# A change to a kernel

A Trainium2 kernel in Tile. Each change is traced through the code before it is run; then its result is given, and at the end why.

## The inputs

From the reference program:

~~~python
kernel_name = 'mk_macaron_d1_jaxref_r4_16e6c2'
_drawn_inputs = setup_inputs
def setup_inputs(seed: int=0):
    np.random.seed(seed)
    _w = jnp.asarray
    def _L0_attn_setup():
        import jax, jax.numpy as jnp
        import numpy as np
        B, T, C = (4, 1024, 256)
        H = 16
        LS = 64
        EPS = 1e-06
        def rmsnorm(x, w):
            xf = x.astype(jnp.float32)
            y = xf * jax.lax.rsqrt(jnp.mean(xf * xf, axis=-1, keepdims=True) + EPS)
            return y.astype(x.dtype) * w
        key = jax.random.key(seed)
        k1, k2, k3 = jax.random.split(key, 3)
        x = jax.random.normal(k1, (B, T, C), dtype=jnp.float32)
        w_qkv = jax.random.normal(k2, (C, 3 * C), dtype=jnp.float32) * (1.0 / np.sqrt(C))
        ln_w = jnp.ones((C,), dtype=jnp.float32)
        w_proj = jax.random.normal(k3, (C, C), dtype=jnp.float32) * (1.0 / np.sqrt(C))
        return {'x': x, 'w_qkv': w_qkv, 'ln_w': ln_w, 'w_proj': w_proj}
    _L0_attn_in = _L0_attn_setup()
    def _L0_ffn_setup():
        import jax, jax.numpy as jnp
        import numpy as np
        B, S, H = (4, 512, 256)
        E, K = (8, 2)
        I_R, I_S = (4 * H, 8 * H)
        CAP_FACTOR = 1.25
        SCALE = 1.0
        key = jax.random.key(seed)
        ks = jax.random.split(key, 9)
        std = 0.02
        return {'x': jax.random.normal(ks[0], (B, S, H), jnp.float32), 'router_w': std * jax.random.normal(ks[1], (E, H), jnp.float32), 'rg': std * jax.random.normal(ks[2], (E, H, I_R), jnp.float32), 'ru': std * jax.random.normal(ks[3], (E, H, I_R), jnp.float32), 'rd': std * jax.random.normal(ks[4], (E, I_R, H), jnp.float32), 'sg': std * jax.random.normal(ks[5], (H, I_S), jnp.float32), 'su': std * jax.random.normal(ks[6], (H, I_S), jnp.float32), 'sd': std * jax.random.normal(ks[7], (I_S, H), jnp.float32)}
    _L0_ffn_in = _L0_ffn_setup()
    _d = {'L0_attn_x': _L0_attn_in['x'], 'L0_attn_w_qkv': _L0_attn_in['w_qkv'], 'L0_attn_ln_w': _L0_attn_in['ln_w'], 'L0_attn_w_proj': _L0_attn_in['w_proj'], 'L0_ffn_router_w': _L0_ffn_in['router_w'], 'L0_ffn_rg': _L0_ffn_in['rg'], 'L0_ffn_ru': _L0_ffn_in['ru'], 'L0_ffn_rd': _L0_ffn_in['rd'], 'L0_ffn_sg': _L0_ffn_in['sg'], 'L0_ffn_su': _L0_ffn_in['su'], 'L0_ffn_sd': _L0_ffn_in['sd']}
    _x0 = _d['L0_attn_x']
    _d['L0_attn_x'] = jax.random.normal(jax.random.fold_in(jax.random.key(seed), 1), (2, 2048, 256), dtype=_x0.dtype)
    del _x0
    return _d
def setup_inputs(seed=0):
    import zlib
    import numpy as np
    out = dict(_drawn_inputs(seed))
    spreads = {'L0_attn_ln_w': (1.0, 0.2)}
    factors = {'L0_ffn_router_w': 3.758, 'L0_ffn_rg': 3.293, 'L0_ffn_ru': 3.254, 'L0_ffn_rd': 3.248}
    for name, (base, spread) in spreads.items():
        noise = np.random.default_rng([zlib.crc32(name.encode()), seed]).standard_normal(out[name].shape)
        drawn = base * np.exp(spread * noise) if base else spread * noise
        out[name] = jnp.asarray(drawn.astype(out[name].dtype))
    for name, factor in factors.items():
        out[name] = (out[name] * factor).astype(out[name].dtype)
    return out
~~~

## The kernel

This version passes the check below.

~~~python
from contextlib import ExitStack, nullcontext
import concourse.bass as bass
import concourse.tile as tile
from concourse import mybir
from concourse._compat import with_exitstack
from concourse.masks import make_identity
F32 = mybir.dt.float32
F32R = mybir.dt.float32r
F16 = mybir.dt.float16
BF16 = mybir.dt.bfloat16
I32 = mybir.dt.int32
U32 = mybir.dt.uint32
AF = mybir.ActivationFunctionType
ALU = mybir.AluOpType
AX = mybir.AxisListType
PSUM = bass.MemoryType.PSUM
DRAM = bass.MemoryType.DRAM
P = 128
H = 256
T = 4096
XW = 260
RT = 10
NB = 8
BT = 512
E = 8
CAP = 640
IR = 1024
IS = 2048
LN_EPS = 1e-5
RMS_EPS = 1.1920929e-07
SUBS = ((0, 384), (384, 256))
TERMS = ((0, 0), (0, 1), (1, 0))
class Ring:
    def __init__(self, pool):
        self.x = [pool.tile([P, 2, RT * P], F32R, name=f"ring{i}") for i in range(2)]
        self.pos = 4
        self.segs = []
    def take(self, n, align=1):
        p = -(-self.pos // align) * align
        self.pos = p + n
        seg = {"p": p, "n": n, "free": False}
        self.segs.append(seg)
        return seg
    def may(self, seg, t):
        q = seg["p"] + t % seg["n"] - RT
        return all(s["free"] for s in self.segs if s is not seg and s["p"] <= q < s["p"] + s["n"])
    def col(self, seg, t):
        return (seg["p"] + t % seg["n"]) % RT * P
    def runs(self, seg, t, nt):
        out = []
        while nt:
            c = self.col(seg, t)
            n = min(nt, RT - c // P)
            out.append((c, n))
            t, nt = t + n, nt - n
        return out
class Net:
    def __init__(self, ctx, tc):
        self.tc = tc
        self.nc = nc = tc.nc
        pool = lambda name, bufs, **k: ctx.enter_context(tc.tile_pool(name=name, bufs=bufs, **k))
        self.cst = pool("cst", 1)
        self.wsh = pool("wsh", 1)
        self.tok = pool("tok", 6)
        self.ring = Ring(pool("xt", 1))
        self.sm = pool("sm", 2)
        self.dr = pool("dr", 1, space=DRAM)
        self.ps_gu = pool("ps_gu", 3, space=PSUM)
        self.pend = None
        self.anchor = None
        c = self.cst
        self.ident = c.tile([P, P], F32, name="ident")
        make_identity(nc, self.ident)
        self.tri = c.tile([P, P], BF16, name="tri")
        nc.gpsimd.memset(self.tri, 1.0)
        nc.gpsimd.affine_select(
            out=self.tri, in_=self.tri, pattern=[[1, P]], compare_op=ALU.is_gt,
            fill=0.0, base=0, channel_multiplier=-1)
        self.ones = c.tile([P, P], BF16, name="ones")
        nc.gpsimd.memset(self.ones, 1.0)
        self.iota8 = c.tile([P, E], F32, name="iota8")
        for e in range(E):
            nc.gpsimd.memset(self.iota8[:, e:e + 1], float(e))
        self.mhalf = c.tile([P, 8], F32, name="mhalf")
        nc.gpsimd.memset(self.mhalf, -0.5)
        self.e1 = c.tile([P, 4], F32, name="e1")
        nc.gpsimd.memset(self.e1, 2.718281828459045)
        tk = c.tile([P, 32], I32, name="tk")
        nc.gpsimd.iota(tk, pattern=[[P, 32]], base=0, channel_multiplier=1)
        self.tokid = c.tile([P, 32], F32, name="tokid")
        nc.vector.tensor_copy(self.tokid, tk)
    def phase(self, name, ntok, nout, nx=1):
        ctx = ExitStack()
        tc = self.tc
        pool = lambda n, bufs, **k: ctx.enter_context(
            tc.tile_pool(name=f"{name}_{n}", bufs=bufs, reuse_waits="tile", **k))
        self.ntok = ntok
        self.hp = pool("hp", 2)
        self.xs = pool("xs", nx)
        self.raw = pool("raw", 2)
        self.at = pool("at", 1)
        self.ps_out = pool("po", nout, space=PSUM)
        self.ps_m = pool("pm", 5 - nout, space=PSUM)
        ctx.callback(lambda: self.defer(None))
        return ctx
    def m1(self, shape, dt, name):
        return self.ps_m.tile(shape, dt, name=name, tag="m")
    def defer(self, f):
        p, self.pend = self.pend, f
        if p is not None:
            p()
    def split(self, hi, lo, src, eng="act"):
        nc = self.nc
        if eng == "act":
            nc.scalar.copy(hi, src)
        else:
            nc.vector.tensor_copy(hi, src)
        nc.vector.tensor_tensor(out=lo, in0=src, in1=hi.bitcast(F32), op=ALU.subtract)
    def load_router(self, router_w):
        nc = self.nc
        r = self.raw.tile([E, H], F32, name="rtr", tag="raw2")
        nc.sync.dma_start(out=r, in_=router_w)
        self.rwt = self.cst.tile([P, 2, P], F32R, name="rwt")
        nc.vector.memset(self.rwt.bitcast(F32), 0.0)
        p = self.m1([P, 2, E], F32, "prt")
        for k in range(2):
            nc.tensor.transpose(p[:, k, :], r[:, k * P:(k + 1) * P], self.ident[:E, :E])
        self.split(self.rwt[:, :, 0:E], self.rwt[:, :, E:2 * E], p)
    def load_shared(self, sg, su, sd):
        nc = self.nc
        w = self.wsh
        self.sgu = w.tile([P, 16, 2, 2, 2, P], F32R, name="sgu")
        self.sdw = w.tile([P, 16, 2, H], F32R, name="sdw")
        for c in range(0, 16, 2):
            r = self.raw.tile([P, 2, 2, 2 * P], F32, name=f"rs{c}", tag="raw")
            for i, s in enumerate((sg, su)):
                nc.sync.dma_start(
                    out=r[:, i], in_=s[:, c * P:(c + 2) * P].rearrange("(k p) f -> p k f", p=P))
            for j in range(2):
                src = r[:, :, :, j * P:(j + 1) * P]
                self.split(self.sgu[:, c + j, 0], self.sgu[:, c + j, 1], src)
            r2 = self.raw.tile([P, 2, H], F32, name=f"rd{c}", tag="raw2")
            nc.sync.dma_start(out=r2, in_=sd[c * P:(c + 2) * P].rearrange("(k p) f -> p k f", p=P))
            self.split(self.sdw[:, c:c + 2, 0], self.sdw[:, c:c + 2, 1], r2)
    def stats(self, x, mv, rstd):
        nc = self.nc
        st = self.sm.tile([P, 6], F32, name="st")
        nc.vector.bn_stats(out=st, in_=x)
        nc.vector.bn_aggr(out=mv, in_=st)
        ve = self.sm.tile([P, 1], F32, name="ve")
        nc.vector.tensor_scalar_add(ve, mv[:, 1:2], LN_EPS)
        nc.gpsimd.tensor_tensor(out=rstd, in0=ve, in1=self.mhalf[:, :1], op=ALU.pow)
    def normalize(self, x, X, mv, rstd):
        self.nc.vector.tensor_scalar(
            out=X, in0=x, scalar1=mv[:, 0:1], scalar2=rstd, op0=ALU.subtract, op1=ALU.mult)
    def transpose_split(self, X, hi, lo):
        p = self.m1([P, 2, P], F32, "ptx")
        for k in range(2):
            self.nc.tensor.transpose(p[:, k, :], X[:, k * P:(k + 1) * P], self.ident)
        self.split(hi, lo, p)
    def to_ring(self, X, seg, t):
        c = self.ring.col(seg, t)
        self.transpose_split(X, *[x[:, :, c:c + P] for x in self.ring.x])
    def front_new(self):
        fb = {"X": [None] * 4, "n": 0}
        fb["mv"] = self.sm.tile([P, 4, 2], F32, name="mv")
        fb["rstd"] = self.sm.tile([P, 4], F32, name="rstd")
        return fb
    def route_init(self, n):
        nc = self.nc
        c = self.cst
        R = {"sc": False, "key": f"scatter{n}"}
        R["run"] = c.tile([P, E], BF16, name=f"run{n}")
        nc.gpsimd.memset(R["run"], 0.0)
        R["xg"] = self.dr.tile([E * CAP, XW], F32, name=f"xg{n}")
        R["acc"] = self.dr.tile([T, H], F32, name=f"acc{n}")
        return R
    def logits(self, fb, t0, nt):
        nc = self.nc
        p = self.m1([P, nt, 2 * E], F32, "pl")
        if nt == 1:
            (c, _), = self.ring.runs(fb["seg"], t0, 1)
            for k in range(2):
                for a in range(2):
                    nc.tensor.matmul(
                        p[:, 0, :], lhsT=self.ring.x[a][:, k, c:c + P], rhs=self.rwt[:, k, 0:2 * E],
                        start=(k == 0 and a == 0), stop=(k == 1 and a == 1))
        else:
            pl = self.m1([P, nt * P], F32, "plt")
            n = 0
            for c, m in self.ring.runs(fb["seg"], t0, nt):
                for k in range(2):
                    for a in range(2):
                        nc.tensor.matmul(
                            pl[:, n:n + m * P], lhsT=self.rwt[:, k, :], rhs=self.ring.x[a][:, k, c:c + m * P],
                            start=(k == 0 and a == 0), stop=(k == 1 and a == 1))
                n += m * P
            lt = self.xs.tile([2 * E, BT], F32, name="lt", bufs=1)[:, :n]
            nc.scalar.copy(lt, pl[:2 * E])
            for t in range(nt):
                nc.tensor.transpose(p[:, t, :], lt[:, t * P:(t + 1) * P], self.ident[:2 * E, :2 * E])
        if t0 == 0:
            fb["L"] = self.sm.tile([P, 4, E], F32, name="L")
        L = fb["L"][:, t0:t0 + nt, :]
        nc.vector.tensor_copy(L, p[:, :, 0:E])
        nc.vector.tensor_tensor(out=L, in0=L, in1=p[:, :, E:2 * E], op=ALU.add)
        yield
    def route(self, R, b, fb):
        nc = self.nc
        sm = self.sm
        mv, rstd = fb["mv"], fb["rstd"]
        js = slice(b * 4, b * 4 + 4)
        rs = sm.tile([P, 4], F32, name="rs")
        nc.vector.tensor_tensor(out=rs, in0=rstd, in1=rstd, op=ALU.mult)
        nc.vector.tensor_tensor(out=rs, in0=rs, in1=mv[:, :, 1], op=ALU.mult)
        nc.vector.tensor_scalar_add(rs, rs, RMS_EPS)
        nc.gpsimd.tensor_tensor(out=rs, in0=rs, in1=self.mhalf[:, :4], op=ALU.pow)
        yield
        L = fb["L"]
        nc.vector.tensor_tensor(out=L, in0=L, in1=rs.unsqueeze(2).to_broadcast([P, 4, E]), op=ALU.mult)
        mx = sm.tile([P, 4, E], F32, name="mx")
        ix = sm.tile([P, 4, E], U32, name="ix")
        for t in range(4):
            nc.vector.max(out=mx[:, t, :], in_=L[:, t, :])
            nc.vector.max_index(out=ix[:, t, :], in_max=mx[:, t, :], in_values=L[:, t, :])
        dl = sm.tile([P, 4], F32, name="dl")
        nc.vector.tensor_tensor(out=dl, in0=mx[:, :, 1], in1=mx[:, :, 0], op=ALU.subtract)
        nc.gpsimd.tensor_tensor(out=dl, in0=self.e1, in1=dl, op=ALU.pow)
        ef = sm.tile([P, 4, 2], F32, name="ef")
        nc.vector.tensor_copy(ef, ix[:, :, 0:2])
        yield
        oh = sm.tile([P, 4, 2, E], F32, name="oh")
        nc.vector.tensor_tensor(
            out=oh, in0=ef.unsqueeze(3).to_broadcast([P, 4, 2, E]),
            in1=self.iota8.unsqueeze(1).unsqueeze(1).to_broadcast([P, 4, 2, E]), op=ALU.is_equal)
        M = sm.tile([P, 4, E], BF16, name="M")
        nc.vector.tensor_tensor(out=M, in0=oh[:, :, 0, :], in1=oh[:, :, 1, :], op=ALU.add)
        C = sm.tile([P, 4, E], BF16, name="C")
        nc.vector.tensor_copy(C[:, 0, :], R["run"])
        for t in range(3):
            nc.vector.tensor_tensor(out=C[:, t + 1, :], in0=C[:, t, :], in1=M[:, t, :], op=ALU.add)
        nc.vector.tensor_tensor(out=R["run"], in0=C[:, 3, :], in1=M[:, 3, :], op=ALU.add)
        yield
        pp = self.m1([P, 4, E], F32, "pp")
        nc.tensor.matmul(pp, lhsT=self.tri, rhs=M, start=True, stop=False)
        nc.tensor.matmul(pp, lhsT=self.ones, rhs=C, start=False, stop=True)
        pk = sm.tile([P, 4, 2, E], F32, name="pk")
        nc.vector.tensor_tensor(
            out=pk, in0=oh, in1=pp.unsqueeze(2).to_broadcast([P, 4, 2, E]), op=ALU.mult)
        pos = sm.tile([P, 4, 2], F32, name="pos")
        nc.vector.tensor_reduce(out=pos, in_=pk, axis=AX.X, op=ALU.add)
        yield
        df = sm.tile([P, 4, 2], F32, name="df")
        nc.vector.scalar_tensor_tensor(
            out=df, in0=ef, scalar=float(CAP), in1=pos, op0=ALU.mult, op1=ALU.add)
        nc.vector.tensor_scalar(
            out=pos, in0=pos, scalar1=float(CAP), scalar2=8192.0, op0=ALU.is_ge, op1=ALU.mult)
        nc.vector.tensor_tensor(out=df, in0=df, in1=pos, op=ALU.add)
        di = sm.tile([P, 4, 2], I32, name="di")
        nc.vector.tensor_copy(di, df)
        w1 = sm.tile([P, 4], F32, name="w1")
        nc.vector.tensor_scalar_add(w1, dl, 1.0)
        nc.vector.reciprocal(w1, w1)
        nc.vector.tensor_scalar_mul(w1, w1, 0.5)
        nc.vector.tensor_tensor(out=dl, in0=dl, in1=w1, op=ALU.mult)
        nc.vector.tensor_tensor(out=w1, in0=w1, in1=dl, op=ALU.subtract)
        yield
        for t in range(4):
            with self.tc.issue_after(self.anchor.ins) if self.anchor else nullcontext():
                self.scatter(R, b, fb, t, di, w1, dl, ef)
            yield
    def scatter(self, R, b, fb, t, di, w1, dl, ef):
        nc = self.nc
        if True:
            X = fb["X"][t]
            for c, v in ((0, self.tokid[:, b * 4 + t:b * 4 + t + 1]), (1, w1[:, t:t + 1]), (2, dl[:, t:t + 1]),
                         (3, ef[:, t, 0:1])):
                nc.gpsimd.tensor_copy(X[:, H + c:H + c + 1], v)
            for k in range(2):
                i = nc.gpsimd.indirect_dma_start(
                    out=R["xg"][:, :],
                    out_offset=bass.IndirectOffsetOnAxis(ap=di[:, t, k:k + 1], axis=0),
                    in_=X, in_offset=None, bounds_check=E * CAP - 1, oob_is_err=False).ins
                if R["sc"]:
                    self.tc.declare_no_dep(i, group=R["key"], reason="each scatter writes rows of its own")
                R["sc"] = True
                self.tc.add_to_no_dep_group(R["key"], i)
    def gate_up(self, wc, runs, h, tanh=False):
        nc = self.nc
        n = sum(m for _, m in runs) * P
        ps = []
        for i in range(2):
            p = self.ps_gu.tile([P, n], F32, name="pgu", tag="gu")
            o = 0
            for c, m in runs:
                j = 0
                for k in range(2):
                    for (w, a) in TERMS:
                        nc.tensor.matmul(
                            p[:, o:o + m * P], lhsT=wc[:, w, i, k, :], rhs=self.ring.x[a][:, k, c:c + m * P],
                            start=(j == 0), stop=(j == 5))
                        j += 1
                o += m * P
            ps.append(p)
            if i == 0:
                s = self.hp.tile([P, BT], F32, name="sl", tag="sl")[:, :n]
                if tanh:
                    nc.scalar.activation(s, p, AF.Tanh, scale=0.5)
                    nc.vector.scalar_tensor_tensor(
                        out=s, in0=s, scalar=1.0, in1=p, op0=ALU.add, op1=ALU.mult)
                else:
                    nc.scalar.activation(s, p, AF.Silu)
                yield
        nc.vector.tensor_tensor(out=s, in0=s, in1=ps[1], op=ALU.mult)
        self.split(h[0], h[1], s)
        yield
    def down(self, outs, nt, h, wd, c, nch):
        nc = self.nc
        for t in range(nt):
            o = outs[t // 2][:, (t % 2) * H:(t % 2 + 1) * H]
            for j, (a, w) in enumerate(TERMS):
                nc.tensor.matmul(
                    o, lhsT=h[a][:, t * P:(t + 1) * P], rhs=wd[:, w, :],
                    start=(c == 0 and j == 0 and t % 2 == 0), stop=(c == nch - 1 and j == 2),
                    skip_group_check=True)
    def hbuf(self):
        hh = self.hp.tile([P, self.ntok], F32R, name="hh")
        hl = self.hp.tile([P, self.ntok], F32R, name="hl")
        return hh, hl
    def res_load(self, src, b):
        res = []
        for i in range(2):
            r = self.tok.tile([P, 2, H], F32, name="xr", bufs=2)
            self.nc.sync.dma_start(
                out=r, in_=src[b * BT + i * 2 * P:b * BT + (i + 1) * 2 * P].rearrange("(t p) f -> p t f", p=P))
            res.append(r)
        return res
    def shared(self, b, seg, src, dst, tanh=False, res=None):
        nc = self.nc
        outs = [self.ps_out.tile([P, BT], F32, name="po", tag="po") for _ in range(2)]
        for c in range(16):
            if c == 2 and res is None:
                res = self.res_load(src, b)
            h = self.hbuf()
            yield from self.gate_up(self.sgu[:, c], self.ring.runs(seg, 0, 4), h, tanh)
            def fin(c=c, h=h):
                self.down(outs, 4, h, self.sdw[:, c], c, 16)
                if c < 15:
                    return
                for i in range(2):
                    nc.vector.scalar_tensor_tensor(
                        out=res[i], in0=outs[i].rearrange("p (t f) -> p t f", f=H), scalar=0.25 if tanh else 0.5,
                        in1=res[i], op0=ALU.mult, op1=ALU.add)
                    nc.sync.dma_start(
                        out=dst[b * BT + i * 2 * P:b * BT + (i + 1) * 2 * P].rearrange("(t p) f -> p t f", p=P),
                        in_=res[i])
            self.defer(fin)
            yield
    def expert_load(self, R, e, hold):
        nc = self.nc
        xe = [None] * 5
        hold["id"] = self.sm.tile([P, 5], I32, name="eid")
        hold["w"] = self.sm.tile([P, 5], F32, name="ew")
        for t in range(7):
            if t < 5:
                xe[t] = self.tok.tile([P, XW], F32, name="y")
                nc.sync.dma_start(out=xe[t], in_=R["xg"][e * CAP + t * P:e * CAP + (t + 1) * P])
            if t == 1:
                hold["seg"] = self.ring.take(5, 5)
            if t >= 2:
                x = xe[t - 2]
                self.to_ring(x, hold["seg"], t - 2)
                w = hold["w"][:, t - 2:t - 1]
                nc.gpsimd.tensor_copy(hold["id"][:, t - 2:t - 1], x[:, H:H + 1])
                nc.vector.tensor_scalar(
                    out=w, in0=x[:, H + 3:H + 4], scalar1=float(e), scalar2=x[:, H + 1:H + 2],
                    op0=ALU.is_equal, op1=ALU.mult)
                nc.vector.tensor_tensor(out=w, in0=w, in1=x[:, H + 2:H + 3], op=ALU.add)
            yield
    def experts(self, R, rg, ru, rd, cur, after):
        nc = self.nc
        for e in range(E):
            seg, ids, wts = cur["seg"], cur["id"], cur["w"]
            outs = [self.ps_out.tile([P, BT], F32, name="po", tag="po") for _ in range(3)]
            cur = {}
            nxt = self.expert_load(R, e + 1, cur) if e < E - 1 else after()
            for c in range(8):
                r = self.raw.tile([P, 2, 2, P], F32, name="re", tag="raw")
                for i, s in enumerate((rg, ru)):
                    nc.sync.dma_start(
                        out=r[:, i], in_=s[e, :, c * P:(c + 1) * P].rearrange("(k p) f -> p k f", p=P))
                r2 = self.raw.tile([P, H], F32, name="re2", tag="raw2")
                nc.sync.dma_start(out=r2, in_=rd[e, c * P:(c + 1) * P])
                wc = self.raw.tile([P, 2, 2, 2, P], F32R, name="wc")
                self.split(wc[:, 0], wc[:, 1], r)
                wd = self.raw.tile([P, 2, H], F32R, name="wd")
                self.split(wd[:, 0], wd[:, 1], r2)
                h = self.hbuf()
                for t0, n in SUBS:
                    hs = [a[:, t0:t0 + n] for a in h]
                    for _ in self.gate_up(wc, self.ring.runs(seg, t0 // P, n // P), hs):
                        pass
                def fin(e=e, c=c, h=h, wd=wd, outs=outs, ids=ids, wts=wts):
                    self.down(outs, 5, h, wd, c, 8)
                    if c < 7:
                        return
                    key = R["key"], e
                    for t in range(5):
                        eo = self.raw.tile([P, H], F32, name="eo", bufs=4)
                        o = outs[t // 2][:, (t % 2) * H:(t % 2 + 1) * H]
                        if t % 2:
                            nc.scalar.activation(eo, o, AF.Copy, scale=wts[:, t:t + 1])
                        else:
                            nc.vector.tensor_scalar_mul(eo, o, wts[:, t:t + 1])
                        i = nc.gpsimd.indirect_dma_start(
                            out=R["acc"][:, :], out_offset=bass.IndirectOffsetOnAxis(ap=ids[:, t:t + 1], axis=0),
                            in_=eo, in_offset=None, bounds_check=T - 1, oob_is_err=False, compute_op=ALU.add).ins
                        if t:
                            self.tc.declare_no_dep(i, group=str(key), reason="an expert's tokens are distinct")
                        self.tc.add_to_no_dep_group(str(key), i)
                self.defer(fin)
                next(nxt, None)
            seg["free"] = True
            for _ in nxt:
                pass
    def attn_init(self, w_qkv, ln_w, w_proj):
        nc = self.nc
        a = self.at
        self.wqkv = a.tile([P, 2, 2, 3 * H], F32R, name="wqkv")
        self.wpr = a.tile([P, 2, 2, H], F32R, name="wpr")
        for k in range(2):
            for c0, n in ((0, 2 * H), (2 * H, H)):
                r = a.tile([P, 2 * H], F32, name="rq", tag="q32")[:, :n]
                nc.sync.dma_start(out=r, in_=w_qkv[k * P:(k + 1) * P, c0:c0 + n])
                self.split(self.wqkv[:, 0, k, c0:c0 + n], self.wqkv[:, 1, k, c0:c0 + n], r)
        wp = w_proj.rearrange("(j r c) f -> r j c f", r=2, c=16)
        for k in range(2):
            r = a.tile([P, H], F32, name="rp", tag="yy")
            for j in range(8):
                nc.sync.dma_start(out=r[j * 16:(j + 1) * 16], in_=wp[k, j])
            self.split(self.wpr[:, 0, k], self.wpr[:, 1, k], r)
        self.lnw = a.tile([P, H], F32, name="lnw")
        nc.sync.dma_start(out=self.lnw, in_=ln_w.unsqueeze(0).to_broadcast([P, H]))
        self.id16 = a.tile([P, P], F16, name="id16")
        nc.vector.tensor_copy(self.id16, self.ident)
        self.mask = a.tile([P, 64], F32, name="mask")
        m2 = a.tile([P, 64], F32, name="m2")
        for m, base in ((self.mask, 0), (m2, -64)):
            nc.gpsimd.memset(m, 0.0)
            nc.gpsimd.affine_select(
                out=m, in_=m, pattern=[[-1, 64]], compare_op=ALU.is_ge, fill=-3.0e38,
                base=base, channel_multiplier=1)
        nc.vector.tensor_copy(self.mask[64:P], m2[64:P])
        self.QS = a.tile([P, 8, 2, 2, 4, 16], F16, name="QS")
        nc.gpsimd.memset(self.QS, 0.0)
        self.V2 = []
        for i in range(2):
            v = a.tile([P, 2, 2, 8, 34], F16, name=f"V2{i}")
            nc.gpsimd.memset(v[:, :, 0, :, 32:33], 1.0)
            nc.gpsimd.memset(v[:, :, 1, :, 32:33], 0.0)
            self.V2.append(v)
    def attn_tile(self, R, j, x2, new_fb):
        nc = self.nc
        a = self.at
        y = self.tok.tile([P, H], F32, name="y")
        nc.sync.dma_start(out=y, in_=R["acc"][j * P:(j + 1) * P])
        yield
        yield
        mv = self.sm.tile([P, 2], F32, name="amv")
        rstd = self.sm.tile([P, 1], F32, name="arstd")
        self.stats(y, mv, rstd)
        yield
        X = a.tile([P, H], F32, name="Xa")
        self.normalize(y, X, mv, rstd)
        yield
        V2 = self.V2[j % 2]
        hi = a.tile([P, 2, P], F32R, name="axh")
        lo = a.tile([P, 2, P], F32R, name="axl")
        self.transpose_split(X, hi, lo)
        yield
        yield
        pqk = self.m1([P, 2, H], F32, "pqk")
        self.project(pqk.rearrange("p a b -> p (a b)"), hi, lo, self.wqkv[:, :, :, 0:2 * H])
        ss = self.sm.tile([P, 2], F32, name="ss")
        qk = a.tile([P, 2, H], F32, name="qk", tag="q32")
        for i in range(2):
            nc.scalar.activation(qk[:, i, :], pqk[:, i, :], AF.Square, accum_out=ss[:, i:i + 1])
        nc.vector.tensor_scalar(
            out=ss, in0=ss, scalar1=1.0 / H, scalar2=1e-6, op0=ALU.mult, op1=ALU.add)
        nc.gpsimd.tensor_tensor(out=ss, in0=ss, in1=self.mhalf[:, :2], op=ALU.pow)
        yield
        yield
        for i in range(2):
            nc.vector.scalar_tensor_tensor(
                out=qk[:, i, :], in0=pqk[:, i, :], scalar=ss[:, i:i + 1], in1=self.lnw,
                op0=ALU.mult, op1=ALU.mult)
        for i in range(2):
            if i == 0:
                for r in range(2):
                    src = qk[:, 0, :].rearrange("p (j r c) -> p j r c", r=2, c=16)[:, :, r, :]
                    src = src.unsqueeze(2).to_broadcast([P, 8, 2, 16])
                    s = self.QS[:, :, r, r]
                    nc.scalar.copy(s[:, :, 0:2, :], src)
                    self.anchor = nc.gpsimd.tensor_tensor(
                        out=s[:, :, 2:4, :], in0=src, in1=s[:, :, 0:2, :], op=ALU.subtract)
            else:
                s = a.tile([P, 16, 4, 16], F16, name="ks")
                src = qk[:, 1, :].rearrange("p (h c) -> p h c", c=16).unsqueeze(2).to_broadcast([P, 16, 2, 16])
                nc.scalar.copy(s[:, :, 0::2, :], src)
                self.anchor = nc.gpsimd.tensor_tensor(
                    out=s[:, :, 1::2, :], in0=src, in1=s[:, :, 0::2, :], op=ALU.subtract)
        QT = a.tile([P, 2, 16, 64], F16, name="QT")
        KT = a.tile([P, 8, P], F16, name="KT")
        for g in range(2):
            nc.sync.dma_start_transpose(
                out=QT[:, g], in_=self.QS[g * 64:(g + 1) * 64].rearrange("p j r s a c -> p (j r s a c)"))
        nc.sync.dma_start_transpose(out=KT, in_=s.rearrange("p h a c -> p (h a c)"))
        yield
        pv = self.m1([P, H], F32, "pv")
        self.project(pv, hi, lo, self.wqkv[:, :, :, 2 * H:])
        vs = a.tile([P, 2, H], F16, name="vs")
        nc.scalar.copy(vs[:, 0, :], pv)
        nc.vector.tensor_tensor(out=vs[:, 1, :], in0=pv, in1=vs[:, 0, :], op=ALU.subtract)
        yield
        S = a.tile([P, 16, 64], F32, name="S")
        for g in range(2):
            p = self.m1([P, 8, 64], F32, "psc")
            for jj in range(8):
                nc.tensor.matmul(
                    p[:, jj, :], lhsT=QT[:, g, 2 * jj:2 * jj + 2, :].rearrange("p r q -> p (r q)"),
                    rhs=KT[:, jj, g * 64:(g + 1) * 64], start=True, stop=True)
            nc.vector.tensor_tensor(
                out=S[:, g * 8:(g + 1) * 8, :], in0=p,
                in1=self.mask.unsqueeze(1).to_broadcast([P, 8, 64]), op=ALU.add)
            yield
        mx = self.sm.tile([P, 16], F32, name="amx")
        nc.vector.tensor_reduce(out=mx, in_=S, axis=AX.X, op=ALU.max)
        self.anchor = nc.gpsimd.tensor_tensor(
            out=S, in0=S, in1=mx.unsqueeze(2).to_broadcast([P, 16, 64]), op=ALU.subtract)
        for g in range(2):
            for d in range(2):
                nc.scalar.copy(
                    V2[d * 64:(d + 1) * 64, g, :, :, 0:32],
                    vs[g * 64:(g + 1) * 64].rearrange("p l (j c) -> p l j c", c=32))
        yield
        nc.scalar.activation(S, S, AF.Exp, scale=0.25)
        yield
        e16 = a.tile([P, 16, 2, 64], F16, name="e16")
        nc.scalar.copy(e16[:, :, 0, :], S)
        self.anchor = nc.gpsimd.tensor_tensor(out=e16[:, :, 1, :], in0=S, in1=e16[:, :, 0, :], op=ALU.subtract)
        ET = a.tile([P, 16, P], F16, name="ET")
        nc.sync.dma_start_transpose(out=ET, in_=e16.rearrange("p h l k -> p (h l k)"))
        yield
        yield
        Y = a.tile([P, 2, 8, 16], F32, name="Y", tag="yy")
        for g in range(2):
            py = self.m1([P, 8, 33], F32, "py")
            for jj in range(8):
                for l in range(2):
                    nc.tensor.matmul(
                        py[:, jj, :], lhsT=ET[:, g * 8 + jj, :], rhs=V2[:, g, l, jj, 0:33], start=(l == 0), stop=(l == 1))
            rc = self.sm.tile([P, 8], F32, name="rc")
            nc.vector.reciprocal(rc, py[:, :, 32])
            for r in range(2):
                sl = slice(r * 64, (r + 1) * 64)
                nc.vector.tensor_tensor(
                    out=Y[sl, g], in0=py[sl, :, r * 16:(r + 1) * 16],
                    in1=rc[sl].unsqueeze(2).to_broadcast([64, 8, 16]), op=ALU.mult)
            yield
        p = self.m1([P, 2, 2, 64], F32, "pyt")
        for g in range(2):
            nc.tensor.transpose(
                p[:, g].rearrange("p r q -> p (r q)"), Y[:, g].rearrange("p j c -> p (j c)"), self.ident)
        yt = [a.tile([P, 2, P], F32R, name=f"yt{i}") for i in range(2)]
        self.split(*[t.rearrange("p r (g q) -> p r g q", q=64) for t in yt], p.rearrange("p g r q -> p r g q"))
        yield
        po = self.m1([P, H], F32, "pao")
        self.project(po, yt[0], yt[1], self.wpr)
        nc.vector.tensor_tensor(out=y, in0=po, in1=y, op=ALU.add)
        nc.sync.dma_start(out=x2[j * P:(j + 1) * P], in_=y)
        yield
        yield from self.front_steps(y, j % 4, new_fb)
    def project(self, ps, hi, lo, w):
        i = 0
        for k in range(2):
            for (x, v) in TERMS:
                self.nc.tensor.matmul(
                    ps, lhsT=(hi, lo)[x][:, k, :], rhs=w[:, v, k, :], start=(i == 0), stop=(i == 5))
                i += 1
    def front_steps(self, y, t, new_fb):
        fb = new_fb(t)
        self.stats(y, fb["mv"][:, t, :], fb["rstd"][:, t:t + 1])
        yield
        X = self.xs.tile([P, XW], F32, name="X")
        fb["X"][t] = X
        self.normalize(y, X[:, :H], fb["mv"][:, t, :], fb["rstd"][:, t:t + 1])
        yield
        while not self.ring.may(fb["seg"], t):
            yield "stall"
        self.to_ring(X, fb["seg"], t)
        fb["n"] += 1
        yield
    def load_tile(self, src, b, t):
        y = self.tok.tile([P, H], F32, name="y")
        self.nc.sync.dma_start(out=y, in_=src[b * BT + t * P:b * BT + (t + 1) * P])
        return y
    def block_front(self, src, b, fb):
        for t in range(4):
            y = self.load_tile(src, b, t)
            yield
            yield from self.front_steps(y, t, lambda t: fb)
class Tiles:
    def __init__(self, make, count, gap):
        self.make, self.count, self.gap = make, count, gap
        self.slot = 0
        self.live = []
        self.extra = []
        self.nxt = 0
    def done(self):
        return self.nxt == self.count and not self.live
    def steps(self):
        if self.slot == self.nxt * self.gap and self.nxt < self.count:
            self.live.append(self.make(self.nxt))
            self.nxt += 1
        for g in list(self.extra):
            r = next(g, "end")
            if r == "end":
                self.extra.remove(g)
            elif r != "stall":
                yield
        for g in list(self.live):
            r = next(g, "end")
            if r == "end":
                self.live.remove(g)
            elif r == "stall":
                return
            yield
        self.slot += 1
def run_slots(tiles, until):
    while not until():
        for _ in tiles.steps():
            pass
def drive(main, tiles, rate):
    credit = 0.0
    side = iter(())
    per = 1.0
    left = 0
    steps = []
    for _ in main:
        credit += 1.0
        for _ in range(2):
            if next(side, "end") == "end":
                break
        if credit >= rate:
            for _ in side:
                pass
            credit -= rate
            if not tiles.done():
                side = tiles.steps()
    for _ in side:
        pass
@with_exitstack
def macaron(ctx, tc, x, w_qkv, ln_w, w_proj, router_w, rg, ru, rd, sg, su, sd, out):
    nc = tc.nc
    x = x.rearrange("b s h -> (b s) h")
    out = out.rearrange("b s h -> (b s) h")
    n = Net(ctx, tc)
    R1 = n.route_init(0)
    R2 = n.route_init(1)
    R2["acc"] = out
    x2 = n.dr.tile([T, H], F32, name="x2")
    fbs = {}
    def new_fb(h, b):
        def get(t):
            if t == 0:
                fb = fbs[(h, b)] = n.front_new()
                if h == 1 and b > NA:
                    fb["seg"] = fbs[(1, NA)]["seg"]
                else:
                    fb["seg"] = n.ring.take(1 if h == 1 and b == NA else 4)
            return fbs[(h, b)]
        return get
    def tail(R, h, b, t):
        fb = fbs[(h, b)]
        if h == 1 and b >= NA:
            yield from n.logits(fb, t, 1)
        elif t == 3:
            yield from n.logits(fb, 0, 4)
        if t == 3:
            yield from n.route(R, b, fbs[(h, b)])
    def tile1(j):
        b, t = divmod(j, 4)
        y = n.load_tile(x, b, t)
        yield
        yield
        yield from n.front_steps(y, t, new_fb(1, b))
        yield from tail(R1, 1, b, t)
    def tile2(j):
        b, t = divmod(j, 4)
        yield from n.attn_tile(R1, j, x2, new_fb(2, b))
        yield from tail(R2, 2, b, t)
    def ready(h, b):
        return lambda: (h, b) in fbs and fbs[(h, b)]["n"] == 4
    def plain_front(src, b, key, align=1, seg=None):
        fb = fbs[key] = n.front_new()
        fb["seg"] = seg or n.ring.take(4, align)
        return n.block_front(src, b, fb)
    def all_shared(key, b, src, dst, **k):
        seg = fbs[key]["seg"]
        yield from n.shared(b, seg, src, dst, **k)
        seg["free"] = True
    def fill(R):
        for e in range(E):
            z = n.raw.tile([P, 5, XW], F32, name="zero")
            nc.gpsimd.memset(z, 0.0)
            nc.vector.tensor_scalar_add(z[:, :, H], n.tokid[:, 0:5], float(T + e * CAP))
            nc.sync.dma_start(out=R["xg"][e * CAP:(e + 1) * CAP].rearrange("(t p) f -> p t f", p=P), in_=z)
            yield
    with n.phase("a", BT, 2, 10):
        n.load_router(router_w)
        tiles = Tiles(tile1, 32, GAP_A)
        run_slots(tiles, ready(1, 0))
        n.load_shared(sg, su, sd)
        for _ in fill(R1):
            pass
        for b in range(NA):
            run_slots(tiles, ready(1, b))
            if b == 2:
                tiles.extra.append(fill(R2))
                for i in range(NA, NB):
                    nc.sync.dma_start(out=R1["acc"][i * BT:(i + 1) * BT], in_=x[i * BT:(i + 1) * BT])
            drive(all_shared((1, b), b, x, R1["acc"]), tiles, RATE_A)
        fbs[(1, NA)]["seg"]["free"] = True
        run_slots(tiles, tiles.done)
        cur = {}
        for _ in n.expert_load(R1, 0, cur):
            pass
    with n.phase("b", CAP, 3):
        n.experts(R1, rg, ru, rd, cur, lambda: plain_front(x, NA, (3, NA), 2))
    with n.phase("c", BT, 2, 6):
        n.attn_init(w_qkv, ln_w, w_proj)
        tiles = Tiles(tile2, 32, GAP_C)
        segs = [n.ring.take(4) for _ in range(NA + 1, NB)]
        for b in range(NA, NB):
            if b < NB - 1:
                nxt = plain_front(x, b + 1, (3, b + 1), seg=segs[b - NA])
            run_slots(tiles, ready(3, b))
            if b < NB - 1:
                tiles.extra.append(nxt)
            drive(all_shared((3, b), b, R1["acc"], R1["acc"], tanh=True), tiles, RATE_C)
        for b in range(8):
            run_slots(tiles, ready(2, b))
            drive(all_shared((2, b), b, x2, R2["acc"], tanh=True), tiles, RATE_C)
        run_slots(tiles, tiles.done)
        cur = {}
        for _ in n.expert_load(R2, 0, cur):
            pass
    with n.phase("d", CAP, 3):
        n.experts(R2, rg, ru, rd, cur, lambda: iter(()))
NA = 5
RATE_A = 1.3
GAP_A = 3
RATE_C = 2.2
GAP_C = 5
_INS = ['L0_attn_x', 'L0_attn_w_qkv', 'L0_attn_ln_w', 'L0_attn_w_proj', 'L0_ffn_router_w', 'L0_ffn_rg',
        'L0_ffn_ru', 'L0_ffn_rd', 'L0_ffn_sg', 'L0_ffn_su', 'L0_ffn_sd']
_OUTS = [((2, 2048, 256), 'float32')]
def kernel(**inputs):
    import numpy as _np
    import concourse.bacc as _bacc
    import concourse.tile as _tile
    from concourse import mybir as _mybir
    from concourse.bass_utils import run_bass_kernel_spmd as _run
    nc = _bacc.Bacc("TRN2", target_bir_lowering=False, num_devices=1)
    arrays, args = {}, []
    for name in _INS:
        a = _np.ascontiguousarray(inputs[name])
        arrays[f"in_{name}_dram"] = a
        args.append(nc.dram_tensor(f"in_{name}_dram", a.shape, _mybir.dt.from_np(a.dtype), kind="ExternalInput").ap())
    for i, (shape, dtype) in enumerate(_OUTS):
        dt = _mybir.dt.from_np(_np.dtype(dtype))
        args.append(nc.dram_tensor(f"out_{i}_dram", shape, dt, kind="ExternalOutput").ap())
    with _tile.TileContext(nc, schedule_with_timeline_sim=True) as tc:
        macaron(tc, *args)
    r = _run(nc, [arrays], core_ids=[0])
    got = tuple(r.results[0][f"out_{i}_dram"] for i in range(len(_OUTS)))
    return got[0]
~~~

## The check

Each version is built for the chip and then run in the instruction-level simulator with its race detector on. The run must end, and the outputs must be finite and agree with the reference within bounds. A version can fail by a data race, a semaphore race, a deadlock, NaN or inf, wrong values, a read of memory that it has not written, or a refusal by the build. The simulator fills memory that was never written with NaN and refuses most reads of bytes that still belong to an earlier tile. Tile gives a tile its slot at its first write; tiles of one tag take their slots in the order in which the code first writes them, while other ready work may be reordered; a deadlock over slots is found when the kernel is built. The race detector takes semaphore waits and drains, with what follows from them, as order. Queue order serves between TensorE's matmuls and transposes, except in the row-tile case below; on another engine it does not order a compute instruction's write after an earlier compute instruction's read, whatever the distance. It also counts as data races, when nothing orders them, two engines on one PSUM bank and 32-partition quadrant, reads included; two matmuls from different row tiles of one tiling mode into one bank and quadrant; and two Pool instructions in which different Q7 cores both read or both write the same 16 partitions, the cores being counted from each operand's start partition. A wait on an engine's compute instruction covers its earlier compute instructions. Most reads of SBUF or PSUM bytes last written under another tensor's name are refused, padding included.

## Change 1, to the kernel above

~~~diff
--- before.py
+++ after.py
@@ -18,7 +18,8 @@
 P = 128
 H = 256
 T = 4096
-XW = 260
+XW = 2 * H + 8
+UP = 2048.0
 RT = 10
 NB = 8
 BT = 512
@@ -61,7 +62,7 @@
         pool = lambda name, bufs, **k: ctx.enter_context(tc.tile_pool(name=name, bufs=bufs, **k))
         self.cst = pool("cst", 1)
         self.wsh = pool("wsh", 1)
-        self.tok = pool("tok", 6)
+        self.tok = pool("tok", YB)
         self.ring = Ring(pool("xt", 1))
         self.sm = pool("sm", 2)
         self.dr = pool("dr", 1, space=DRAM)
@@ -148,19 +149,24 @@
         nc.vector.bn_stats(out=st, in_=x)
         nc.vector.bn_aggr(out=mv, in_=st)
         ve = self.sm.tile([P, 1], F32, name="ve")
-        nc.vector.tensor_scalar_add(ve, mv[:, 1:2], LN_EPS)
+        nc.vector.tensor_scalar(
+            out=ve, in0=mv[:, 1:2], scalar1=LN_EPS, scalar2=1.0 / UP ** 2, op0=ALU.add, op1=ALU.mult)
         nc.gpsimd.tensor_tensor(out=rstd, in0=ve, in1=self.mhalf[:, :1], op=ALU.pow)
-    def normalize(self, x, X, mv, rstd):
-        self.nc.vector.tensor_scalar(
-            out=X, in0=x, scalar1=mv[:, 0:1], scalar2=rstd, op0=ALU.subtract, op1=ALU.mult)
-    def transpose_split(self, X, hi, lo):
-        p = self.m1([P, 2, P], F32, "ptx")
-        for k in range(2):
-            self.nc.tensor.transpose(p[:, k, :], X[:, k * P:(k + 1) * P], self.ident)
-        self.split(hi, lo, p)
-    def to_ring(self, X, seg, t):
-        c = self.ring.col(seg, t)
-        self.transpose_split(X, *[x[:, :, c:c + P] for x in self.ring.x])
+    def planes(self, x, xp, mv, rstd):
+        nc = self.nc
+        z = self.tok.tile([P, H], F32, name="z", bufs=2)
+        nc.vector.tensor_scalar(
+            out=z, in0=x, scalar1=mv[:, 0:1], scalar2=rstd, op0=ALU.subtract, op1=ALU.mult)
+        nc.scalar.mul(xp[:, 0:H], z, 1.0 / UP)
+        nc.vector.scalar_tensor_tensor(
+            out=xp[:, H:2 * H], in0=xp[:, 0:H], scalar=-UP, in1=z, op0=ALU.mult, op1=ALU.add)
+    def turn(self, xp, hi, lo):
+        xt = self.tok.tile([P, 4, P], F16, name="xt", bufs=XTB)
+        self.nc.sync.dma_start_transpose(out=xt, in_=xp[:, 0:2 * H])
+        self.spread(xt, hi, lo)
+    def spread(self, xt, hi, lo):
+        self.nc.gpsimd.tensor_copy(hi, xt[:, 0:2])
+        self.nc.scalar.mul(lo, xt[:, 2:4], 1.0 / UP)
     def front_new(self):
         fb = {"X": [None] * 4, "n": 0}
         fb["mv"] = self.sm.tile([P, 4, 2], F32, name="mv")
@@ -172,7 +178,7 @@
         R = {"sc": False, "key": f"scatter{n}"}
         R["run"] = c.tile([P, E], BF16, name=f"run{n}")
         nc.gpsimd.memset(R["run"], 0.0)
-        R["xg"] = self.dr.tile([E * CAP, XW], F32, name=f"xg{n}")
+        R["xg"] = self.dr.tile([E * CAP, XW], F16, name=f"xg{n}")
         R["acc"] = self.dr.tile([T, H], F32, name=f"acc{n}")
         return R
     def logits(self, fb, t0, nt):
@@ -195,10 +201,11 @@
                             pl[:, n:n + m * P], lhsT=self.rwt[:, k, :], rhs=self.ring.x[a][:, k, c:c + m * P],
                             start=(k == 0 and a == 0), stop=(k == 1 and a == 1))
                 n += m * P
-            lt = self.xs.tile([2 * E, BT], F32, name="lt", bufs=1)[:, :n]
-            nc.scalar.copy(lt, pl[:2 * E])
-            for t in range(nt):
-                nc.tensor.transpose(p[:, t, :], lt[:, t * P:(t + 1) * P], self.ident[:2 * E, :2 * E])
+            for h in range(0, nt, 2):
+                lt = self.xs.tile([2 * E, 2 * P], F32, name="lt", bufs=1)
+                nc.scalar.copy(lt, pl[:2 * E, h * P:(h + 2) * P])
+                for t in range(2):
+                    nc.tensor.transpose(p[:, h + t, :], lt[:, t * P:(t + 1) * P], self.ident[:2 * E, :2 * E])
         if t0 == 0:
             fb["L"] = self.sm.tile([P, 4, E], F32, name="L")
         L = fb["L"][:, t0:t0 + nt, :]
@@ -213,7 +220,8 @@
         rs = sm.tile([P, 4], F32, name="rs")
         nc.vector.tensor_tensor(out=rs, in0=rstd, in1=rstd, op=ALU.mult)
         nc.vector.tensor_tensor(out=rs, in0=rs, in1=mv[:, :, 1], op=ALU.mult)
-        nc.vector.tensor_scalar_add(rs, rs, RMS_EPS)
+        nc.vector.tensor_scalar(
+            out=rs, in0=rs, scalar1=1.0 / UP ** 2, scalar2=RMS_EPS, op0=ALU.mult, op1=ALU.add)
         nc.gpsimd.tensor_tensor(out=rs, in0=rs, in1=self.mhalf[:, :4], op=ALU.pow)
         yield
         L = fb["L"]
@@ -273,9 +281,10 @@
         nc = self.nc
         if True:
             X = fb["X"][t]
+            tag = X[:, 2 * H:XW].bitcast(F32)
             for c, v in ((0, self.tokid[:, b * 4 + t:b * 4 + t + 1]), (1, w1[:, t:t + 1]), (2, dl[:, t:t + 1]),
                          (3, ef[:, t, 0:1])):
-                nc.gpsimd.tensor_copy(X[:, H + c:H + c + 1], v)
+                nc.gpsimd.tensor_copy(tag[:, c:c + 1], v)
             for k in range(2):
                 i = nc.gpsimd.indirect_dma_start(
                     out=R["xg"][:, :],
@@ -358,24 +367,25 @@
             yield
     def expert_load(self, R, e, hold):
         nc = self.nc
-        xe = [None] * 5
-        hold["id"] = self.sm.tile([P, 5], I32, name="eid")
-        hold["w"] = self.sm.tile([P, 5], F32, name="ew")
-        for t in range(7):
-            if t < 5:
-                xe[t] = self.tok.tile([P, XW], F32, name="y")
-                nc.sync.dma_start(out=xe[t], in_=R["xg"][e * CAP + t * P:e * CAP + (t + 1) * P])
-            if t == 1:
-                hold["seg"] = self.ring.take(5, 5)
-            if t >= 2:
-                x = xe[t - 2]
-                self.to_ring(x, hold["seg"], t - 2)
-                w = hold["w"][:, t - 2:t - 1]
-                nc.gpsimd.tensor_copy(hold["id"][:, t - 2:t - 1], x[:, H:H + 1])
-                nc.vector.tensor_scalar(
-                    out=w, in0=x[:, H + 3:H + 4], scalar1=float(e), scalar2=x[:, H + 1:H + 2],
-                    op0=ALU.is_equal, op1=ALU.mult)
-                nc.vector.tensor_tensor(out=w, in0=w, in1=x[:, H + 2:H + 3], op=ALU.add)
+        rows = R["xg"][e * CAP:(e + 1) * CAP]
+        xt = self.at.tile([P, 4, CAP], F16, name="xe", tag="S")
+        nc.sync.dma_start_transpose(out=xt, in_=rows[:, 0:2 * H])
+        tag = self.sm.tile([P, 5, 8], F16, name="tag")
+        nc.sync.dma_start(out=tag, in_=rows[:, 2 * H:XW].rearrange("(t p) f -> p t f", p=P))
+        yield
+        yield
+        tag = tag.bitcast(F32)
+        ids = hold["id"] = self.sm.tile([P, 5], I32, name="eid")
+        w = hold["w"] = self.sm.tile([P, 5], F32, name="ew")
+        seg = hold["seg"] = self.ring.take(5, 5)
+        nc.gpsimd.tensor_copy(ids, tag[:, :, 0])
+        nc.vector.scalar_tensor_tensor(
+            out=w, in0=tag[:, :, 3], scalar=float(e), in1=tag[:, :, 1], op0=ALU.is_equal, op1=ALU.mult)
+        nc.vector.tensor_tensor(out=w, in0=w, in1=tag[:, :, 2], op=ALU.add)
+        yield
+        for t0, n in SUBS:
+            c = self.ring.col(seg, t0 // P)
+            self.spread(xt[:, :, t0:t0 + n], *[x[:, :, c:c + n] for x in self.ring.x])
             yield
     def experts(self, R, rg, ru, rd, cur, after):
         nc = self.nc
@@ -441,10 +451,8 @@
             self.split(self.wpr[:, 0, k], self.wpr[:, 1, k], r)
         self.lnw = a.tile([P, H], F32, name="lnw")
         nc.sync.dma_start(out=self.lnw, in_=ln_w.unsqueeze(0).to_broadcast([P, H]))
-        self.id16 = a.tile([P, P], F16, name="id16")
-        nc.vector.tensor_copy(self.id16, self.ident)
         self.mask = a.tile([P, 64], F32, name="mask")
-        m2 = a.tile([P, 64], F32, name="m2")
+        m2 = self.sm.tile([P, 64], F32, name="m2", bufs=1)
         for m, base in ((self.mask, 0), (m2, -64)):
             nc.gpsimd.memset(m, 0.0)
             nc.gpsimd.affine_select(
@@ -470,13 +478,14 @@
         rstd = self.sm.tile([P, 1], F32, name="arstd")
         self.stats(y, mv, rstd)
         yield
-        X = a.tile([P, H], F32, name="Xa")
-        self.normalize(y, X, mv, rstd)
+        xa = a.tile([P, 2 * H], F16, name="xa")
+        self.planes(y, xa, mv, rstd)
+        yield
         yield
         V2 = self.V2[j % 2]
-        hi = a.tile([P, 2, P], F32R, name="axh")
-        lo = a.tile([P, 2, P], F32R, name="axl")
-        self.transpose_split(X, hi, lo)
+        hi = a.tile([P, 2, P], F32R, name="axh", tag="th")
+        lo = a.tile([P, 2, P], F32R, name="axl", tag="tl")
+        self.turn(xa, hi, lo)
         yield
         yield
         pqk = self.m1([P, 2, H], F32, "pqk")
@@ -522,7 +531,7 @@
         nc.scalar.copy(vs[:, 0, :], pv)
         nc.vector.tensor_tensor(out=vs[:, 1, :], in0=pv, in1=vs[:, 0, :], op=ALU.subtract)
         yield
-        S = a.tile([P, 16, 64], F32, name="S")
+        S = a.tile([P, 16, 64], F32, name="S", tag="S")
         for g in range(2):
             p = self.m1([P, 8, 64], F32, "psc")
             for jj in range(8):
@@ -567,11 +576,13 @@
                     out=Y[sl, g], in0=py[sl, :, r * 16:(r + 1) * 16],
                     in1=rc[sl].unsqueeze(2).to_broadcast([64, 8, 16]), op=ALU.mult)
             yield
+        y = self.tok.tile([P, H], F32, name="y")
+        nc.sync.dma_start(out=y, in_=R["acc"][j * P:(j + 1) * P])
         p = self.m1([P, 2, 2, 64], F32, "pyt")
         for g in range(2):
             nc.tensor.transpose(
                 p[:, g].rearrange("p r q -> p (r q)"), Y[:, g].rearrange("p j c -> p (j c)"), self.ident)
-        yt = [a.tile([P, 2, P], F32R, name=f"yt{i}") for i in range(2)]
+        yt = [a.tile([P, 2, P], F32R, name=f"y{i}", tag=i) for i in ("th", "tl")]
         self.split(*[t.rearrange("p r (g q) -> p r g q", q=64) for t in yt], p.rearrange("p g r q -> p r g q"))
         yield
         po = self.m1([P, H], F32, "pao")
@@ -591,13 +602,15 @@
         fb = new_fb(t)
         self.stats(y, fb["mv"][:, t, :], fb["rstd"][:, t:t + 1])
         yield
-        X = self.xs.tile([P, XW], F32, name="X")
+        X = self.xs.tile([P, XW], F16, name="X")
         fb["X"][t] = X
-        self.normalize(y, X[:, :H], fb["mv"][:, t, :], fb["rstd"][:, t:t + 1])
+        self.planes(y, X, fb["mv"][:, t, :], fb["rstd"][:, t:t + 1])
+        yield
         yield
         while not self.ring.may(fb["seg"], t):
             yield "stall"
-        self.to_ring(X, fb["seg"], t)
+        c = self.ring.col(fb["seg"], t)
+        self.turn(X, *[x[:, :, c:c + P] for x in self.ring.x])
         fb["n"] += 1
         yield
     def load_tile(self, src, b, t):
@@ -711,9 +724,10 @@
         seg["free"] = True
     def fill(R):
         for e in range(E):
-            z = n.raw.tile([P, 5, XW], F32, name="zero")
+            z = n.raw.tile([P, 5, XW], F16, name="zero")
             nc.gpsimd.memset(z, 0.0)
-            nc.vector.tensor_scalar_add(z[:, :, H], n.tokid[:, 0:5], float(T + e * CAP))
+            nc.vector.tensor_scalar_add(
+                z[:, :, 2 * H:XW].bitcast(F32)[:, :, 0], n.tokid[:, 0:5], float(T + e * CAP))
             nc.sync.dma_start(out=R["xg"][e * CAP:(e + 1) * CAP].rearrange("(t p) f -> p t f", p=P), in_=z)
             yield
     with n.phase("a", BT, 2, 10):
@@ -762,6 +776,8 @@
 GAP_A = 3
 RATE_C = 2.2
 GAP_C = 5
+XTB = 2
+YB = 5
 _INS = ['L0_attn_x', 'L0_attn_w_qkv', 'L0_attn_ln_w', 'L0_attn_w_proj', 'L0_ffn_router_w', 'L0_ffn_rg',
         'L0_ffn_ru', 'L0_ffn_rd', 'L0_ffn_sg', 'L0_ffn_su', 'L0_ffn_sd']
 _OUTS = [((2, 2048, 256), 'float32')]
@@ -780,7 +796,7 @@
     for i, (shape, dtype) in enumerate(_OUTS):
         dt = _mybir.dt.from_np(_np.dtype(dtype))
         args.append(nc.dram_tensor(f"out_{i}_dram", shape, dt, kind="ExternalOutput").ap())
-    with _tile.TileContext(nc, schedule_with_timeline_sim=True) as tc:
+    with _tile.TileContext(nc) as tc:
         macaron(tc, *args)
     r = _run(nc, [arrays], core_ids=[0])
     got = tuple(r.results[0][f"out_{i}_dram"] for i in range(len(_OUTS)))
~~~

### Trace

1. The hunks in order.
- `XW` = 520 F16 columns, `UP` = 2048; `tok` bufs 6 to 5.
- `stats` gives rstd times 2048. `planes` writes two F16 planes through tag `z` (2 bufs). `turn` DMA-transposes into tag `xt` (2 bufs). `spread` copies into F32R on GpSimd and ScalarE.
- `xg` becomes F16 [5120, 520].
- `logits`: `lt` halved to [16, 256], two trips.
- `route`: `rs` rescaled. `scatter`: tag columns through `bitcast(F32)`.
- `expert_load`: one transpose from DRAM into `xe` (pool `at`, tag "S"), one `tag` load.
- `attn_init`: `id16` dropped, `m2` moved to `sm`.
- `attn_tile`: `xa`, tags "th"/"tl" shared with `yt`, one more yield, a second load of `y`.
- `front_steps`: F16 `X`, one more yield. `fill`: F16 `zero`.
- `schedule_with_timeline_sim` dropped.

2. Do the scales come out? `ve = (var+eps)/UP²`, so `rstd` = 2048·r and `z` = 2048·xn. The high plane is F16(`z`/2048) = F16(xn). The low plane is `z` − 2048·hi = 2048·(xn − hi), at most about 2 for |xn| near 4, inside F16 range. `spread` multiplies it by 1/2048. In `route`, rstd²·var/UP² + RMS_EPS equals the old expression. hi holds 11 significant bits and lo the next 11, and the terms hi·Whi, hi·Wlo, lo·Whi of `TERMS` still apply. The arithmetic is equivalent.

3. Is the layout of the transposes right? `xt` [P, 4, P] from [128 tokens, 512]. By the form of `KT` [P, 8, P] from [128, 1024], out[p, j, tok] = in[tok, j·128+p]. Blocks 0:2 are hi k=0,1, blocks 2:4 are lo k=0,1, matching `ring.x[a][:, k, cols]`. The dtype is 2 bytes, the destination SBUF, token counts 128 and 640 are multiples of 16, and all are issued from `nc.sync`, one stream, as the Trainium skill's "DMA: Bandwidth & Descriptors" requires. That page asks 32-byte SBUF alignment; `X` rows are 1040 bytes, but the slice `0:2*H` starts at the tile's start. Whether a DRAM source with pitch 1040 bytes and 640 rows is accepted in one call, the Trainium skill does not say.

4. Are the new operands legal? `tag` in `scatter` starts at byte 1024 of `X`, a multiple of 4. In `fill` the strides are 1040 bytes, also a multiple of 4. `nc.gpsimd.tensor_copy(hi, xt[:, 0:2])` touches SBUF only, partitions 0 to 127 on both sides, so each Q7 core keeps its own 16. The `scalar_tensor_tensor` in `planes` has both inputs starting at partition 0. No illegal operand shows.

5. Is every byte written before reading? `X[:, 0:512]` by `planes`, `X[:, 512:520]` by the four copies in `scatter` before the indirect DMA. `fill` memsets all of `z` and covers all 8·640 rows of `xg`. Pad rows carry id ≥ 4096, weight 0·0+0 = 0, and are dropped by `bounds_check=T - 1`. Nothing unwritten is read.

6. Ring positions in `expert_load`. `take(5, 5)` gives p%10 of 0 or 5. `SUBS` gives columns c..c+384 and c+384..c+640, ending at 640 or 1280 = RT·P, no wrap. Consecutive experts alternate halves. `take` falls on the third `next` as against the second before; the order of segments is the same. The generator has 5 yields within the 8 `next` calls per expert.

7. `lt` with one buf: trip 0 copies `pl[:16, 0:256]`, two transposes read it, trip 1 takes the slot after them. `p` and `pl` are two live tiles of tag "m" with 3 bufs; the write order is `pl`, then `p`. No cycle.

8. Steps of `attn_tile`, counted from tile j's start slot s, one step per slot without stalls. 0 load `y`; 2 stats; 3 `planes`; 5 `turn` writes `hi`, `lo`; 7 `pqk` project; 9 QS, KT; 10 `pv` project, last read of `hi`, `lo`; 11, 12 scores into `S`; 13 max; 14 Exp; 15 `e16`, last read of `S`; 17, 18 `py`; 19 second `y`, `pyt`, split into `yt`; 20 `po` project reads `yt`; 21 stats; 22 `planes`; 24 ring `turn`. Tiles start every 5 slots, older tiles first in `self.live`.

9. Do the shared tags "th"/"tl" (one buf) cycle? Slot s+15: tile j+1 is at step 10 and reads its `hi`, then tile j+2 at step 5 writes its `hi`. That order fits one slot. Slot s+19: tile j at step 19 writes `yt` under "th", while the holder is `hi` of tile j+2, at step 9 in this slot. Its `pv` project comes at step 10, slot s+20. So `yt(j)` must wait for `pv(j+2)`, written later in the code.

10. The order inside slot s+20: tile j step 20 writes `po(j)` (tag "m"), which reads `yt(j)`; tile j+1 step 15; tile j+2 step 10 writes `pv(j+2)` (tag "m"), reading `hi(j+2)`. Tiles of one tag are first written in code order, so `pv(j+2)` is first written after `po(j)`. The first matmul of `po(j)` reads `yt[0]`, which needs the slot of "th", released only after `pv(j+2)` has read `hi(j+2)`. The chain is `po(j)` → `yt(j)` → release of `hi(j+2)` → `pv(j+2)` → `po(j)`.

11. Does it occur on real trips? For j = 0: tile 0 starts at slot 0, tile 2 at slot 10. `hi(2)` is written at slot 15, `yt(0)` at slot 19, `po(0)` then `pv(2)` at slot 20. Stalls come only from `front_steps` at step 24 and do not advance `slot`; none can fall before slot 24 for a live tile, and a stall in `extra` does not stop the live tiles. `drive` and `run_slots` run whole slots. The cycle is present at the first trip, and again for every j up to 29. Before the change `yt0`, `yt1` had tags of their own, so the dependency is new. The count of step 8 checked again: yields before `turn` are 2+1+2 = 5; before `pv` 5+2+2+1 = 10; before `yt` 10+1+2+1+1+2+2 = 19.

12. Remaining places. Tag "S": `S(j)` lives steps 11 to 15, `S(j+1)` starts at step 16 of j; `xe` in phase c follows all tiles. The second `y` reloads the same rows of `R1["acc"]`, which no write changes between the two loads. Tag `y` with 5 bufs: first `y` lives steps 0 to 3, second 19 to 22, plus `block_front` and phase a loads of similar life. Space: `z` adds 2 KiB, `xt` 2 KiB, `xa` 1 KiB, `xe` 5 KiB in pool `at`; one `y` buf, `Xa`, `id16`, half of `lt` and the two `yt` tiles go. The full total is not formed; the net change is small.

13. Weighing. The values, layouts and written bytes hold. The slot cycle of steps 9 to 11 is fixed by code order and holds on every schedule, and such a deadlock is found at the build. A refusal for space or for the DRAM transpose of step 3 is possible but not shown by any line. The forecast is a deadlock over the "th"/"tl" and "m" slots in phase c.

Verdict before the run: it deadlocks (chance of passing: 13 in 100).

### Result

The version deadlocked.

~~~text
DeadlockException: Deadlock detected!
Tile y_10669 (needed by I-10670, InstDMACopy from kernel.py::618) is waiting for a slot of tag 'y' (without tag= or offset=, a tile's tag is its name) of pool 'tok' (bufs=5); all of that tag's slots are held by y_10222, y_10298, y_10354, y_10563, y_10655.
Tile yth_10227 (needed by I-10229, InstTensorCopy from kernel.py::116) is waiting for a slot of tag 'th' of pool 'c_at' (bufs=1); all of that tag's slots are held by axh_10010.
If the tiles on a line above must be live at the same time, raise bufs= for their tag or give some of them another tag.
  line 799, in kernel: with _tile.TileContext(nc) as tc:
~~~

## Trying a fix

Steps 9 to 11 found it: `yth_10227` waits for tag 'th', held by `axh_10010`. The 'y' line (`y_10669`, five holders) is the backlog. A repair needs windows free from `yt` to `po`; tags "vs" and "yy" supply them without the 2 KiB of new tags.

~~~diff
--- before.py
+++ after.py
@@ -583,5 +583,5 @@
             nc.tensor.transpose(
                 p[:, g].rearrange("p r q -> p (r q)"), Y[:, g].rearrange("p j c -> p (j c)"), self.ident)
-        yt = [a.tile([P, 2, P], F32R, name=f"y{i}", tag=i) for i in ("th", "tl")]
+        yt = [a.tile([P, 2, P], F32R, name=f"y{i}", tag=i) for i in ("vs", "yy")]
         self.split(*[t.rearrange("p r (g q) -> p r g q", q=64) for t in yt], p.rearrange("p g r q -> p r g q"))
         yield
~~~

`vs(j+1)` is last read at slot s+18, `yt(j)` lives from s+19 to s+20, and `vs(j+2)` follows `po(j)` in code. `Y(j)` is finished by the transposes feeding `yt(j)`, and `Y(j+1)` starts at s+22. Both tags already take 1 KiB, so space does not grow; phase c counts to about 207.7 KiB, near the limit. That total, or the DRAM transpose, could still fail, yet a pass is likelier. Chance of passing: 76 in 100.

The patched version produced NaN or inf.

~~~text
NonfiniteError: zero_334 has 12 nonfinite elements, 0.003605769230769231%
~~~

### A second try, on top of the first

The first fault is gone: the build ended and the run began, showing a fault the deadlock hid. `zero_334` has 128·5·520 = 332800 F16 elements; 12 of them are 0.0036 %. `fill` writes F32 ids 4096 + 640e + n into them. From 8192 up, an integer's low five bits are bits 10 to 14 of the lower half-word, the F16 exponent, so ids of 31 modulo 32 read as NaN or inf. For e = 6 the ids 8192 to 8575 give 384/32 = 12. The F16 view of the row, set by change 1, is at fault; `X` and `tag` carry the weights `w1` and `dl` the same way. Rows must travel as F32, with F16 views of the planes only. Finite F16 pairs never form a nonfinite F32.

~~~diff
--- before.py
+++ after.py
@@ -19,5 +19,5 @@
 H = 256
 T = 4096
-XW = 2 * H + 8
+XW = H + 4
 UP = 2048.0
 RT = 10
@@ -179,5 +179,5 @@
         R["run"] = c.tile([P, E], BF16, name=f"run{n}")
         nc.gpsimd.memset(R["run"], 0.0)
-        R["xg"] = self.dr.tile([E * CAP, XW], F16, name=f"xg{n}")
+        R["xg"] = self.dr.tile([E * CAP, XW], F32, name=f"xg{n}")
         R["acc"] = self.dr.tile([T, H], F32, name=f"acc{n}")
         return R
@@ -282,5 +282,5 @@
         if True:
             X = fb["X"][t]
-            tag = X[:, 2 * H:XW].bitcast(F32)
+            tag = X[:, H:XW]
             for c, v in ((0, self.tokid[:, b * 4 + t:b * 4 + t + 1]), (1, w1[:, t:t + 1]), (2, dl[:, t:t + 1]),
                          (3, ef[:, t, 0:1])):
@@ -370,10 +370,9 @@
         rows = R["xg"][e * CAP:(e + 1) * CAP]
         xt = self.at.tile([P, 4, CAP], F16, name="xe", tag="S")
-        nc.sync.dma_start_transpose(out=xt, in_=rows[:, 0:2 * H])
-        tag = self.sm.tile([P, 5, 8], F16, name="tag")
-        nc.sync.dma_start(out=tag, in_=rows[:, 2 * H:XW].rearrange("(t p) f -> p t f", p=P))
-        yield
-        yield
-        tag = tag.bitcast(F32)
+        nc.sync.dma_start_transpose(out=xt, in_=rows[:, 0:H].bitcast(F16))
+        tag = self.sm.tile([P, 5, 4], F32, name="tag")
+        nc.sync.dma_start(out=tag, in_=rows[:, H:XW].rearrange("(t p) f -> p t f", p=P))
+        yield
+        yield
         ids = hold["id"] = self.sm.tile([P, 5], I32, name="eid")
         w = hold["w"] = self.sm.tile([P, 5], F32, name="ew")
@@ -603,7 +602,8 @@
         self.stats(y, fb["mv"][:, t, :], fb["rstd"][:, t:t + 1])
         yield
-        X = self.xs.tile([P, XW], F16, name="X")
+        X = self.xs.tile([P, XW], F32, name="X")
         fb["X"][t] = X
-        self.planes(y, X, fb["mv"][:, t, :], fb["rstd"][:, t:t + 1])
+        xp = X[:, 0:H].bitcast(F16)
+        self.planes(y, xp, fb["mv"][:, t, :], fb["rstd"][:, t:t + 1])
         yield
         yield
@@ -611,5 +611,5 @@
             yield "stall"
         c = self.ring.col(fb["seg"], t)
-        self.turn(X, *[x[:, :, c:c + P] for x in self.ring.x])
+        self.turn(xp, *[x[:, :, c:c + P] for x in self.ring.x])
         fb["n"] += 1
         yield
@@ -725,8 +725,7 @@
     def fill(R):
         for e in range(E):
-            z = n.raw.tile([P, 5, XW], F16, name="zero")
+            z = n.raw.tile([P, 5, XW], F32, name="zero")
             nc.gpsimd.memset(z, 0.0)
-            nc.vector.tensor_scalar_add(
-                z[:, :, 2 * H:XW].bitcast(F32)[:, :, 0], n.tokid[:, 0:5], float(T + e * CAP))
+            nc.vector.tensor_scalar_add(z[:, :, H], n.tokid[:, 0:5], float(T + e * CAP))
             nc.sync.dma_start(out=R["xg"][e * CAP:(e + 1) * CAP].rearrange("(t p) f -> p t f", p=P), in_=z)
             yield
~~~

Every row is 260 F32 words, the same 1040 bytes, so space and pitch stay. Ids and weights are read only as F32, and both transposes see only finite F16 planes. New is a `bitcast` from F32 to F16 on a DRAM slice and on `X`, widening the last dimension; it may be refused. The layout of the 640-row transpose and the DMA order are still unproven by a run. A pass is somewhat likelier than not. Chance of passing: 70 in 100.

The patched version passed the check.

The run confirms that both messages are gone and the 640-row DRAM transpose passes; the patched version was not run on a chip. The first patch cures the cycle; `vs` and `Y` now wait for `po`. The last one only quiets the check: the same bytes move under an F32 name. "Rows must travel as F32" is too strong: values encoded to be finite in F16 would serve too. No run tested the `X` and `tag` hunks alone.

## Why change 1 failed

The deciding rule comes from the check: tiles of one tag are first written in code order, and in slot s+20 `po(j)` comes before `pv(j+2)` under "m". A single-buf tag shared by `hi` and `yt` closes a cycle with that order. Before the change each of these tiles had a tag of its own, so neither waited for the other.

The second fault has another rule, also the check's: values must be finite. As the message applied it to the tile `zero`, finiteness goes by the dtype under which the bytes are read, not by what they mean. F32 fields inside an F16 row that moves as F16 are therefore judged as F16 halves. Before the change `zero`, `X` and `xg` were F32 throughout, so each id and weight was judged as the finite number it is. The bits themselves were never wrong.

On a chip. The build stops while the instructions are being ordered, so no program exists and nothing reaches a chip.

The trace in hindsight. Steps 9 and 10 decided the first run, on step 8's count, which recounts correctly: `turn` at 5, `pv` at 10, `yt` at 19, `po` at 20.

Step 12 gave the lifetimes of `y` without foreseeing that the message would also list that tag. That wait is likely downstream of the cycle: the patched version passes with `YB = 5` kept.

Steps 4 and 5 asked whether the `bitcast(F32)` columns were aligned and written, but not what their halves are as F16 values. That was the second fault, which the deadlock hid and the trace did not name. Step 13 carried the gap on: its "The values, layouts and written bytes hold" is right for the bits, but not for the F16 elements that the check judges.

Step 12 left the space total unformed, and step 3 left the DRAM transpose open. The patched version passes with both, so neither was a fault.

To carry over. When a change merges two tiles under one single-buf tag in interleaved generators, place each tile's first write and last read on the slot timeline. If another tile's write falls inside a holder's span, check whether the holder's last reader is ordered behind a consumer of that write, for instance through the first-write order of a second shared tag. When fields of a wider dtype are packed into a narrower row, check also whether their halves are finite in the row's dtype.
